# A change to a kernel

A Trainium2 kernel in Tile for eight cores. Each change is traced through the code before it is run; then its result is given, and at the end why.

## The inputs

From the reference program:

~~~python
kernel_name = 'mk_xattn_ffn_d1_seqx_r8_8c8be4'
~~~

The reference program's inputs, by name, type and shape, before any split over the cores:

~~~text
x: bfloat16 [4, 256, 256]
ctx_2048: bfloat16 [4, 256, 256]
mask_Bx1xS2_ff0: bfloat16 [4, 1, 256]
L0_ffn_gate_w: bfloat16 [16, 256]
L0_ffn_w1: bfloat16 [16, 176, 256]
L0_ffn_w2: bfloat16 [16, 256, 176]
L0_ffn_w3: bfloat16 [16, 176, 256]
L0_ffn_sw1: bfloat16 [352, 256]
L0_ffn_sw2: bfloat16 [256, 352]
L0_ffn_sw3: bfloat16 [352, 256]
~~~

## The kernel

This version passes the check below.

~~~python
import concourse.bass as bass
from concourse import mybir
from concourse.libnrt import PhysicalAddress, get_dma_mask_from_physical, logical_to_physical_core_id
from concourse.masks import make_identity
F32 = mybir.dt.float32
BF16 = mybir.dt.bfloat16
I16 = mybir.dt.int16
ALU = mybir.AluOpType
ACTF = mybir.ActivationFunctionType
AX = mybir.AxisListType
ENG = mybir.EngineType
ALL8 = ("core_a", "core_b", "hbm")
INTER = 176
UNIT = 352
PAD = 384 - UNIT
NU = 9
SH = 8
REST = UNIT - 8 * PAD
def input_shard_spec():
    return {
        "x": (("core_a", "core_b"), "hbm", None),
        "ctx_2048": (("core_a", "core_b"), None, None),
        "mask_Bx1xS2_ff0": (("core_a", "core_b"), None, None),
        "L0_ffn_w1": (ALL8, None, None),
        "L0_ffn_w2": (ALL8, None, None),
        "L0_ffn_w3": (ALL8, None, None),
    }
def kernel(tc, ins, outs):
    nc = tc.nc
    x, ctx, mask = ins["x"], ins["ctx_2048"], ins["mask_Bx1xS2_ff0"]
    out = outs[0]
    groups = [list(range(8))]
    V, S, G, T = nc.vector, nc.scalar, nc.gpsimd, nc.tensor
    with tc.sbuf_pool(name="cst", bufs=1) as cp, \
            tc.psum_pool(name="ps", bufs=5) as pp, tc.psum_pool(name="ph", bufs=2) as ph, \
            tc.psum_pool(name="py", bufs=1) as py, \
            tc.manual_schedule(engines={ENG.PE, ENG.Activation, ENG.DVE, ENG.Pool, ENG.SP}):
        def ct(shape, dt, name):
            return cp.tile(shape, dt, name=name)
        def ps(shape, dt, name):
            return pp.tile(shape, dt, name=name, tag="ps")
        def pt(shape, dt, name):
            return ph.tile(shape, dt, name=name, tag="ph")
        x_sb = ct([128, 256], BF16, "x_sb")
        c_sb = ct([128, 2, 256], BF16, "c_sb")
        mk = ct([128, 256], BF16, "mk")
        gw = ct([16, 256], BF16, "gw")
        w2n = ct([128, 2, 384], BF16, "w2n")
        sw2n = ct([128, 2, REST], BF16, "sw2n")
        nat = {}
        def load_up(nm, w, t=None):
            if t is None:
                t = ct([88, 4, 256], BF16, nm + "n")
            nc.sync.dma_start(out=t[:], in_=w.rearrange("(c p) d -> p c d", p=88))
            nat[nm] = t
        sw2 = ins["L0_ffn_sw2"].rearrange("(h p) i -> p h i", p=128)
        nc.sync.dma_start(out=x_sb[:], in_=x.rearrange("b s d -> (b s) d"))
        for h in range(2):
            nc.sync.dma_start(out=c_sb[:, h], in_=ctx[0, h * 128:(h + 1) * 128, :])
        S.preload_act_table(ACTF.Silu)
        load_up("w1", ins["L0_ffn_w1"].rearrange("e i d -> (e i) d"))
        load_up("w3", ins["L0_ffn_w3"].rearrange("e i d -> (e i) d"))
        pid = nc.scalar.partition_id()
        nc.scalar.dma_start(out=w2n[:, :, UNIT:384], in_=sw2[:, :, bass.ds(pid * PAD, PAD)])
        load_up("sw1", ins["L0_ffn_sw1"])
        nc.scalar.dma_start(out=gw[:], in_=ins["L0_ffn_gate_w"][:, :])
        nc.scalar.dma_start(out=mk[:], in_=mask[0, 0:1, :].broadcast_to([128, 256]))
        nat_sw3 = ct([88, 4, 256], BF16, "sw3n")
        idf = ct([128, 128], F32, "idf")
        idb = ct([128, 128], BF16, "idb")
        one = ct([1, 128], F32, "one")
        mhalf = ct([128, 1], F32, "mhalf")
        am = {c: ct([1, 1], F32, "am" + c) for c in "xc"}
        ama = {c: ct([1, 9, 1], F32, "ama" + c) for c in "xc"}
        W1 = ct([128, NU, 2, UNIT], BF16, "W1")
        W3 = ct([128, NU, 2, UNIT], BF16, "W3")
        W2 = ct([128, NU, 3, 256], BF16, "W2")
        my1 = ct([128, 2, UNIT], BF16, "my1")
        my3 = ct([128, 2, UNIT], BF16, "my3")
        my2 = ct([128, 3, 256], BF16, "my2")
        fin = ct([128, 256], BF16, "fin")
        every = ct([128, 8, 256], BF16, "every")
        h_all = ct([128, NU, 384], BF16, "h_all")
        s_all = ct([128, NU, UNIT], BF16, "s_all")
        make_identity(nc, idf[:])
        make_identity(nc, idb[:])
        V.memset(mhalf[:], -0.5)
        V.memset(one[:], 1.0 / 448.0)
        for c in "xc":
            V.memset(ama[c][:, 8, :], 1e-12)
        V.memset(every[:], 0.0)
        with tc.collective(replica_groups=groups, sems=6,
                           shared_outs=[ama["x"][:, 0:8], ama["c"][:, 0:8], W1[:, 0:8], W3[:, 0:8], W2[:, 0:8], every[:]]) as cc:
            s_ax, s_ac, s_w1, s_w3, s_w2, s_out = cc.sems
            s_am = {"x": s_ax, "c": s_ac}
            def up_t(nm, p=None, ks=(0, 1)):
                if p is None:
                    p = ps([128, 2, UNIT], BF16, "wt")
                for k in ks:
                    for c in range(4):
                        T.transpose(p[:, k, c * 88:(c + 1) * 88], nat[nm][:, c, k * 128:(k + 1) * 128], idb[0:88, 0:88])
                return p
            def share(dst, src, sem):
                cc.remote_dma_broadcast_einops(dst[:, 0:8].rearrange("p r k i -> p r (k i)"), src[:].rearrange("p k i -> p (k i)"),
                                               remote_sem=sem, repeat="R p f -> S p R f")
            def send_max(c):
                cc.remote_dma_broadcast_einops(ama[c][:, 0:8], am[c][:], remote_sem=s_am[c], repeat="R p f -> S p R f")
            warm = pt([128, 512], F32, "warm")
            cf = c_sb[:].rearrange("p h n -> p (h n)")
            def busy(n, cols=512):
                for _ in range(n):
                    T.matmul(warm[:, 0:cols], idb[:], idb[:] if cols == 128 else cf[:, 0:cols], start=True, stop=True)
            busy(16, 128)
            st = ct([128, 6], F32, "st")
            mv = ct([128, 2], F32, "mv")
            ve = ct([128, 1], F32, "ve")
            rstd = ct([128, 1], F32, "rstd")
            xc = ct([128, 256], F32, "xc")
            xn = ct([128, 256], F32, "xn")
            rm = ct([128, 1], F32, "rm")
            cm = ct([128, 2], F32, "cm")
            cmm = ct([128, 1], F32, "cmm")
            xa = ct([128, 1], F32, "xa")
            def late_w2(e):
                nc.sync.dma_start(out=w2n[:, :, e * INTER:(e + 1) * INTER], in_=ins["L0_ffn_w2"][e, :, :].rearrange("(h p) i -> p h i", p=128))
            V.bn_stats(st[:], x_sb[:])
            V.tensor_reduce(cm[:, 0:1], c_sb[:, 0], AX.X, ALU.max, apply_absolute_value=True)
            V.bn_aggr(mv[:], st[:])
            V.tensor_reduce(cm[:, 1:2], c_sb[:, 1], AX.X, ALU.max, apply_absolute_value=True)
            V.tensor_scalar(ve[:], mv[:, 1:2], 1e-5, None, ALU.add)
            V.tensor_tensor(cmm[:], cm[:, 0:1], cm[:, 1:2], ALU.max)
            G.tensor_tensor(rstd[:], ve[:], mhalf[:], ALU.pow)
            V.tensor_scalar(xc[:], x_sb[:], mv[:, 0:1], None, ALU.subtract)
            G.tensor_reduce(am["c"][:], cmm[:], AX.C, ALU.max)
            send_max("c")
            V.memset(w2n[0:1, 0, 0:UNIT], 0.0)
            late_w2(0)
            late_w2(1)
            V.tensor_reduce(rm[:], xc[:], AX.X, ALU.max, apply_absolute_value=True)
            V.memset(nat_sw3[0:1, 0, 0:2], 0.0)
            load_up("sw3", ins["L0_ffn_sw3"], nat_sw3)
            nc.sync.dma_start(out=sw2n[:], in_=sw2[:, :, 8 * PAD:UNIT])
            G.tensor_tensor(xa[:], rm[:], rstd[:], ALU.mult)
            G.tensor_reduce(am["x"][:], xa[:], AX.C, ALU.max)
            send_max("x")
            S.mul(xn[:], xc[:], rstd[:])
            p1 = up_t("w1")
            S.copy(my1[:], p1[:])
            share(W1, my1, s_w1)
            gwf = ct([16, 256], F32, "gwf")
            xm = ct([128, 256], F32, "xm")
            G.tensor_copy(gwf[:], gw[:])
            G.tensor_tensor(xm[:], x_sb[:], mk[:], ALU.add)
            amp, amx, sc = {}, {}, {}
            inv = ct([128, 1], F32, "inv")
            def spread(c):
                cc.wait_inc(s_am[c], 16, acquire=[ama[c][:, 0:8]])
                amp[c] = pt([128, 9], F32, "amp" + c)
                T.matmul(amp[c][:], one[:], ama[c][:, :, 0], start=True, stop=True)
                amx[c], sc[c] = ct([128, 1], F32, "amx" + c), ct([128, 1], F32, "sc" + c)
            def amax(c):
                V.tensor_reduce(amx[c][:], amp[c][:], AX.X, ALU.max)
            def scale(c):
                V.reciprocal(sc[c][:], amx[c][:])
            p3 = up_t("w3", None, (0,))
            xnT = py.tile([128, 256], F32, name="xnT", tag="py")
            for k in range(2):
                T.transpose(xnT[:, k * 128:(k + 1) * 128], xn[:, k * 128:(k + 1) * 128], idf[:])
            xnS = ct([128, 256], F32, "xnS")
            S.copy(xnS[:], xnT[:])
            spread("c")
            up_t("w3", p3, (1,))
            spread("x")
            q1 = up_t("sw1")
            qx = ct([128, 256], BF16, "qx")
            qc = ct([128, 512], BF16, "qc")
            vx, vmx, mx, yx = (ct([128, 256], BF16, n) for n in ("vx", "vmx", "mx", "yx"))
            vc, vmc, mc, yc = (ct([128, 512], BF16, n) for n in ("vc", "vmc", "mc", "yc"))
            xsx = ct([128, 256], F32, "xsx")
            xsc = ct([128, 512], F32, "xsc")
            h0, h1 = slice(0, 256), slice(256, 512)
            def floor_(vm, v):
                V.tensor_scalar(vm, v, 2.0 ** -6, 16.0, ALU.max, ALU.mult)
            def magic(m, vm):
                V.tensor_scalar(m.bitcast(I16), vm.bitcast(I16), 0x7F80, 0x0040, ALU.bitwise_and, ALU.bitwise_or)
            def add(y, xs, m):
                V.scalar_tensor_tensor(y, xs, -448.0, m, ALU.max, ALU.add)
            amax("c")
            scale("c")
            S.activation(vc[:, h1], cf[:, h1], ACTF.Abs, scale=sc["c"][:])
            S.activation(vc[:, h0], cf[:, h0], ACTF.Abs, scale=sc["c"][:])
            V.tensor_scalar(xsc[:], cf, sc["c"][:], 448.0, ALU.mult, ALU.min)
            floor_(vmc[:, h1], vc[:, h1])
            amax("x")
            magic(mc[:, h1], vmc[:, h1])
            scale("x")
            S.activation(vx[:], xnS[:], ACTF.Abs, scale=sc["x"][:])
            floor_(vmc[:, h0], vc[:, h0])
            add(yc[:, h1], xsc[:, h1], mc[:, h1])
            G.tensor_tensor(qc[:, h1], yc[:, h1], mc[:, h1], ALU.subtract)
            magic(mc[:, h0], vmc[:, h0])
            V.tensor_scalar(xsx[:], xnS[:], sc["x"][:], 448.0, ALU.mult, ALU.min)
            add(yc[:, h0], xsc[:, h0], mc[:, h0])
            G.tensor_tensor(qc[:, h0], yc[:, h0], mc[:, h0], ALU.subtract)
            floor_(vmx[:], vx[:])
            V.tensor_tensor(inv[:], amx["x"][:], amx["c"][:], ALU.mult)
            magic(mx[:], vmx[:])
            add(yx[:], xsx[:], mx[:])
            V.tensor_tensor(qx[:], yx[:], mx[:], ALU.subtract)
            S.copy(my3[:], p3[:])
            share(W3, my3, s_w3)
            S.copy(W1[:, SH], q1[:])
            q3 = up_t("sw3")
            V.tensor_copy(W3[:, SH], q3[:])
            gwp = pt([128, 2, 16], F32, "gwp")
            for k in range(2):
                T.transpose(gwp[:, k, :], gwf[:, k * 128:(k + 1) * 128], idf[0:16, 0:16])
            gwT = ct([128, 2, 16], F32, "gwT")
            S.mul(gwT[:], gwp[:], 0.5)
            p2 = ps([128, 3, 256], BF16, "wt")
            for c in range(3):
                for hh in range(2):
                    T.transpose(p2[:, c, hh * 128:(hh + 1) * 128], w2n[:, hh, c * 128:(c + 1) * 128], idb[:])
            S.copy(my2[:], p2[:])
            share(W2, my2, s_w2)
            at = ps([128, 256], F32, "at")
            for k in range(2):
                T.matmul(at[:], qx[:, k * 128:(k + 1) * 128], qc[:, k * 256:(k + 1) * 256], start=k == 0, stop=k == 1)
            x1 = ct([128, 256], F32, "x1")
            rsum = ct([128, 1], F32, "rsum")
            V.scalar_tensor_tensor(x1[:], at[:], inv[:], xm[:], ALU.mult, ALU.add, accum_out=rsum[:])
            busy(2)
            busy(1, 256)
            st2 = ct([128, 6], F32, "st2")
            mv2 = ct([128, 2], F32, "mv2")
            ve2 = ct([128, 1], F32, "ve2")
            rs2 = ct([128, 1], F32, "rs2")
            tf = ct([128, 256], F32, "tf")
            tT = ct([128, 2, 128], BF16, "tT")
            tTf = ct([128, 2, 128], F32, "tTf")
            V.tensor_scalar(tf[:], x1[:], 256.0, rsum[:], ALU.mult, ALU.subtract)
            V.bn_stats(st2[:], x1[:])
            tpf = [ps([128, 128], F32, f"tpf{k}") for k in range(2)]
            for k in range(2):
                T.transpose(tpf[k][:], tf[:, k * 128:(k + 1) * 128], idf[:])
            busy(1)
            for k in range(2):
                S.copy(tT[:, k, :], tpf[k][:])
            V.bn_aggr(mv2[:], st2[:])
            V.tensor_scalar(ve2[:], mv2[:, 1:2], 1e-5, 65536.0, ALU.add, ALU.mult)
            G.tensor_tensor(rs2[:], ve2[:], mhalf[:], ALU.pow)
            for k in range(2):
                V.tensor_copy(tTf[:, k, :], tpf[k][:])
            q2 = pt([128, 256], BF16, "q2")
            for hh in range(2):
                T.transpose(q2[0:REST, hh * 128:(hh + 1) * 128], sw2n[:, hh, :], idb[:])
            V.tensor_copy(W2[0:REST, SH, 0, :], q2[0:REST, :])
            cc.wait_inc(s_w1, 16, acquire=[W1[:, 0:8]])
            cc.wait_inc(s_w3, 16, acquire=[W3[:, 0:8]])
            cc.wait_inc(s_w2, 16, acquire=[W2[:, 0:8]])
            hT = {}
            done = []
            def chunks(u):
                return ((0, REST),) if u == SH else tuple((c, 128) for c in range(3))
            def mm_a(u):
                a = ps([128, UNIT], F32, "a")
                for k in range(2):
                    T.matmul(a[:], tT[:, k, :], W1[:, u, k, :], start=k == 0, stop=k == 1)
                S.activation(s_all[:, u, :], a[:], ACTF.Silu, scale=rs2[:])
            def mm_b(u, b=None):
                if b is None:
                    b = ps([128, UNIT], F32, "b")
                for k in range(2):
                    T.matmul(b[:], tT[:, k, :], W3[:, u, k, :], start=k == 0, stop=k == 1)
                return b
            def gate(u, b):
                for e in range(2):
                    c = slice(e * INTER, (e + 1) * INTER)
                    V.scalar_tensor_tensor(h_all[:, u, c], b[:, c], g[:, 2 * u + e:2 * u + e + 1], s_all[:, u, c], ALU.mult, ALU.mult)
            def gate_shared(b):
                n = 8 * PAD
                V.scalar_tensor_tensor(h_all[:, 0:8, UNIT:384], b[:, 0:n].rearrange("p (r c) -> p r c", r=8), rs2[:],
                                       s_all[:, SH, 0:n].rearrange("p (r c) -> p r c", r=8), ALU.mult, ALU.mult)
                V.scalar_tensor_tensor(h_all[:, SH, 0:REST], b[:, n:UNIT], rs2[:], s_all[:, SH, n:UNIT], ALU.mult, ALU.mult)
            def tr(u):
                hp = pt([128, 3, 128], BF16, "hp")
                hT[u] = ct([128, 3, 128], BF16, f"hT{u}")
                for c, n in chunks(u):
                    T.transpose(hp[0:n, c, :], h_all[:, u, c * 128:c * 128 + n], idb[:])
                if u == SH:
                    S.copy(hT[u][0:REST, 0, :], hp[0:REST, 0, :])
                else:
                    S.copy(hT[u][:], hp[:])
            def mm_y(u):
                done.append(u)
                for c, n in chunks(u):
                    T.matmul(yp[:], hT[u][0:n, c, :], W2[0:n, u, c, :], start=len(done) == 1 and c == 0,
                             stop=len(done) == NU and c == chunks(u)[-1][0])
            m8 = ct([128, 8], F32, "m8")
            d = ct([128, 16], F32, "d")
            th = ct([128, 16], F32, "th")
            den = ct([128, 16], F32, "den")
            ex = ct([128, 16], F32, "ex")
            sm = ct([128, 1], F32, "sm")
            gm = ct([128, 16], F32, "gm")
            g = ct([128, 16], F32, "g")
            mm_a(SH)
            mm_a(0)
            lgp = pt([128, 16], F32, "lgp")
            for k in range(2):
                T.matmul(lgp[:], tTf[:, k, :], gwT[:, k, :], start=k == 0, stop=k == 1)
            V.max(m8[:], lgp[:])
            V.tensor_scalar(d[:], lgp[:], m8[:, 0:1], None, ALU.subtract)
            S.activation(th[:], d[:], ACTF.Tanh, scale=rs2[:])
            bs = mm_b(SH)
            gate_shared(bs)
            V.tensor_scalar(den[:], th[:], -1.0, 1.0, ALU.mult, ALU.add)
            V.reciprocal(den[:], den[:])
            V.scalar_tensor_tensor(ex[:], th[:], 1.0, den[:], ALU.add, ALU.mult, accum_out=sm[:])
            V.scalar_tensor_tensor(gm[:], lgp[:], m8[:, 1:2], ex[:], ALU.is_ge, ALU.mult)
            V.reciprocal(sm[:], sm[:])
            V.tensor_scalar(g[:], gm[:], sm[:], rs2[:], ALU.mult, ALU.mult)
            for u in range(1, 6):
                mm_a(u)
            b0 = mm_b(0, py.tile([128, UNIT], F32, name="b0", tag="py"))
            gate(0, b0)
            mm_a(6)
            b1 = mm_b(1)
            gate(1, b1)
            tr(SH)
            mm_a(7)
            yp = py.tile([128, 256], F32, name="yp", tag="py")
            after = {5: [("y", SH)], 6: [("y", 0)], 7: [("y", 1), ("t", 6), ("y", 2), ("y", 3), ("t", 7)] + [("y", u) for u in range(4, 8)]}
            for u in range(2, 8):
                gate(u, mm_b(u))
                tr(u - 2)
                for kind, v in after.get(u, ()):
                    (mm_y if kind == "y" else tr)(v)
            V.tensor_tensor(fin[:], yp[:], x1[:], ALU.add)
            for arm in tc.SwitchCoreId([ENG.Pool]):
                node, rank = arm.node_id_4, arm.logical % 8
                first = arm.logical - rank
                def phys(r):
                    return logical_to_physical_core_id(first + r, node, trn_type="TRN2")
                to = PhysicalAddress.from_phys(phys(0), node_id=node)
                cc.remote_dma(every[:, rank, :], fin[:], remote_sem=s_out, pid=to.pnc, routing_id=to.rid,
                              dma_engine_mask=get_dma_mask_from_physical(phys(rank), phys(0)))
                if rank == 0:
                    total = sum(get_dma_mask_from_physical(phys(r), phys(0)).bit_count() for r in range(8))
                    cc.wait_inc(s_out, total, acquire=[every[:]])
        nc.sync.dma_start(out=out.rearrange("b s d -> (b s) d").rearrange("(r p) f -> p r f", p=128), in_=every[:])
~~~

## The check

Each version is built for the chip and then run in the instruction-level simulator with its race detector on. The run must end, and the outputs must be finite and agree with the reference within bounds. A version can fail by a data race, a semaphore race, a deadlock, NaN or inf, wrong values, a read of memory that it has not written, or a refusal by the build. The simulator fills memory that was never written with NaN and refuses most reads of bytes that still belong to an earlier tile. Tile gives a tile its slot at its first write; tiles of one tag take their slots in the order in which the code first writes them, while other ready work may be reordered; a deadlock over slots is found when the kernel is built. The race detector takes semaphore waits and drains, with what follows from them, as order. Queue order serves between TensorE's matmuls and transposes, except in the row-tile case below; on another engine it does not order a compute instruction's write after an earlier compute instruction's read, whatever the distance. It also counts as data races, when nothing orders them, two engines on one PSUM bank and 32-partition quadrant, reads included; two matmuls from different row tiles of one tiling mode into one bank and quadrant; and two Pool instructions in which different Q7 cores both read or both write the same 16 partitions, the cores being counted from each operand's start partition. A wait on an engine's compute instruction covers its earlier compute instructions. Most reads of SBUF or PSUM bytes last written under another tensor's name are refused, padding included.

## Change 1, to the kernel above

~~~diff
--- before.py
+++ after.py
@@ -129,11 +129,11 @@
             V.tensor_reduce(cm[:, 1:2], c_sb[:, 1], AX.X, ALU.max, apply_absolute_value=True)
             V.tensor_scalar(ve[:], mv[:, 1:2], 1e-5, None, ALU.add)
             V.tensor_tensor(cmm[:], cm[:, 0:1], cm[:, 1:2], ALU.max)
-            G.tensor_tensor(rstd[:], ve[:], mhalf[:], ALU.pow)
+            V.memset(w2n[0:1, 0, INTER - 2:INTER + 2], 0.0)
             V.tensor_scalar(xc[:], x_sb[:], mv[:, 0:1], None, ALU.subtract)
             G.tensor_reduce(am["c"][:], cmm[:], AX.C, ALU.max)
             send_max("c")
-            V.memset(w2n[0:1, 0, 0:UNIT], 0.0)
+            G.tensor_tensor(rstd[:], ve[:], mhalf[:], ALU.pow)
             late_w2(0)
             late_w2(1)
             V.tensor_reduce(rm[:], xc[:], AX.X, ALU.max, apply_absolute_value=True)
@@ -179,10 +179,10 @@
             xsx = ct([128, 256], F32, "xsx")
             xsc = ct([128, 512], F32, "xsc")
             h0, h1 = slice(0, 256), slice(256, 512)
-            def floor_(vm, v):
-                V.tensor_scalar(vm, v, 2.0 ** -6, 16.0, ALU.max, ALU.mult)
-            def magic(m, vm):
-                V.tensor_scalar(m.bitcast(I16), vm.bitcast(I16), 0x7F80, 0x0040, ALU.bitwise_and, ALU.bitwise_or)
+            def floor_(vm, v, e=V):
+                e.tensor_scalar(vm, v, 2.0 ** -6, 16.0, ALU.max, ALU.mult)
+            def magic(m, vm, e=V):
+                e.tensor_scalar(m.bitcast(I16), vm.bitcast(I16), 0x7F80, 0x0040, ALU.bitwise_and, ALU.bitwise_or)
             def add(y, xs, m):
                 V.scalar_tensor_tensor(y, xs, -448.0, m, ALU.max, ALU.add)
             amax("c")
@@ -190,23 +190,23 @@
             S.activation(vc[:, h1], cf[:, h1], ACTF.Abs, scale=sc["c"][:])
             S.activation(vc[:, h0], cf[:, h0], ACTF.Abs, scale=sc["c"][:])
             V.tensor_scalar(xsc[:], cf, sc["c"][:], 448.0, ALU.mult, ALU.min)
+            amax("x")
             floor_(vmc[:, h1], vc[:, h1])
-            amax("x")
+            floor_(vmc[:, h0], vc[:, h0], G)
             magic(mc[:, h1], vmc[:, h1])
+            magic(mc[:, h0], vmc[:, h0], G)
             scale("x")
             S.activation(vx[:], xnS[:], ACTF.Abs, scale=sc["x"][:])
-            floor_(vmc[:, h0], vc[:, h0])
             add(yc[:, h1], xsc[:, h1], mc[:, h1])
             G.tensor_tensor(qc[:, h1], yc[:, h1], mc[:, h1], ALU.subtract)
-            magic(mc[:, h0], vmc[:, h0])
             V.tensor_scalar(xsx[:], xnS[:], sc["x"][:], 448.0, ALU.mult, ALU.min)
             add(yc[:, h0], xsc[:, h0], mc[:, h0])
             G.tensor_tensor(qc[:, h0], yc[:, h0], mc[:, h0], ALU.subtract)
             floor_(vmx[:], vx[:])
-            V.tensor_tensor(inv[:], amx["x"][:], amx["c"][:], ALU.mult)
             magic(mx[:], vmx[:])
             add(yx[:], xsx[:], mx[:])
             V.tensor_tensor(qx[:], yx[:], mx[:], ALU.subtract)
+            V.tensor_tensor(inv[:], amx["x"][:], amx["c"][:], ALU.mult)
             S.copy(my3[:], p3[:])
             share(W3, my3, s_w3)
             S.copy(W1[:, SH], q1[:])
@@ -224,13 +224,13 @@
             S.copy(my2[:], p2[:])
             share(W2, my2, s_w2)
             at = ps([128, 256], F32, "at")
-            for k in range(2):
-                T.matmul(at[:], qx[:, k * 128:(k + 1) * 128], qc[:, k * 256:(k + 1) * 256], start=k == 0, stop=k == 1)
+            for k in (1, 0):
+                T.matmul(at[:], qx[:, k * 128:(k + 1) * 128], qc[:, k * 256:(k + 1) * 256], start=k == 1, stop=k == 0)
             x1 = ct([128, 256], F32, "x1")
             rsum = ct([128, 1], F32, "rsum")
             V.scalar_tensor_tensor(x1[:], at[:], inv[:], xm[:], ALU.mult, ALU.add, accum_out=rsum[:])
             busy(2)
-            busy(1, 256)
+            busy(1, 384)
             st2 = ct([128, 6], F32, "st2")
             mv2 = ct([128, 2], F32, "mv2")
             ve2 = ct([128, 1], F32, "ve2")
@@ -251,10 +251,6 @@
             G.tensor_tensor(rs2[:], ve2[:], mhalf[:], ALU.pow)
             for k in range(2):
                 V.tensor_copy(tTf[:, k, :], tpf[k][:])
-            q2 = pt([128, 256], BF16, "q2")
-            for hh in range(2):
-                T.transpose(q2[0:REST, hh * 128:(hh + 1) * 128], sw2n[:, hh, :], idb[:])
-            V.tensor_copy(W2[0:REST, SH, 0, :], q2[0:REST, :])
             cc.wait_inc(s_w1, 16, acquire=[W1[:, 0:8]])
             cc.wait_inc(s_w3, 16, acquire=[W3[:, 0:8]])
             cc.wait_inc(s_w2, 16, acquire=[W2[:, 0:8]])
@@ -306,11 +302,15 @@
             g = ct([128, 16], F32, "g")
             mm_a(SH)
             mm_a(0)
+            q2 = pt([128, 256], BF16, "q2")
+            for hh in range(2):
+                T.transpose(q2[0:REST, hh * 128:(hh + 1) * 128], sw2n[:, hh, :], idb[:])
             lgp = pt([128, 16], F32, "lgp")
             for k in range(2):
                 T.matmul(lgp[:], tTf[:, k, :], gwT[:, k, :], start=k == 0, stop=k == 1)
             V.max(m8[:], lgp[:])
             V.tensor_scalar(d[:], lgp[:], m8[:, 0:1], None, ALU.subtract)
+            V.tensor_copy(W2[0:REST, SH, 0, :], q2[0:REST, :])
             S.activation(th[:], d[:], ACTF.Tanh, scale=rs2[:])
             bs = mm_b(SH)
             gate_shared(bs)
~~~

### Trace

**Step 1. The hunks in order.**
- Hunk 1: the Pool `pow` into `rstd` moves behind the `am["c"]` reduce and `send_max("c")`. The DVE memset of `w2n` moves earlier and shrinks from columns 0:352 to `INTER - 2:INTER + 2`, which is 174:178.
- Hunk 2: `floor_` and `magic` take an engine argument.
- Hunk 3: `amax("x")` moves before `floor_` of h1. The h0 `floor_` and `magic` go to Pool (`vc`, `vmc`, `mc`). `inv` moves behind `qx`.
- Hunk 4: the `at` accumulation runs k = 1, then 0. `busy(1, 256)` becomes `busy(1, 384)`.
- Hunks 5 and 6: `q2` (tag "ph", 2 slots) and its copy to `W2[0:REST, SH, 0, :]` move behind `mm_a(0)`. The copy follows `V.max` and the `d` instruction.

**Step 2. Does the smaller memset leave bytes of `w2n` unwritten?** The loads write `w2n[:, :, e * INTER:(e + 1) * INTER]`: columns 0:176 for e = 0 and 176:352 for e = 1, on all 128 partitions and both h. The scalar DMA writes `UNIT:384`. Together these cover 0:384, and the zeros at 174:178 are overwritten. Columns 174 and 175 overlap load 0, while 176 and 177 overlap load 1, so each load has a write-after-write dependency on the memset that Tile tracks. The `p2` transposes read after all of them. An SBUF operand of four bf16 elements starting at byte 348 of its row is element-aligned. There are no NaN bytes and no unordered pair here.

**Step 3. Is `rstd` still produced before its readers?** The readers are `G.tensor_tensor(xa[:], rm[:], rstd[:], ALU.mult)` and `S.mul(xn[:], xc[:], rstd[:])`, both later in the text. The inputs `ve` and `mhalf` are written before. New Pool order: reduce `am["c"]`, its send, `pow`, `xa`, reduce `am["x"]`. The reduce writes partition 0 of `am["c"]`, while `pow` writes `rstd`, a different tile. Every operand starts at partition 0, so core k serves partitions 16k to 16k+15 in `pow` and `xa` alike. The reduce reads `cmm`, which no neighbour writes. The reads of `cmm` and `ve` touch separate tiles. Whether different Q7 cores meet on the same 16 partitions closes on the operand start partitions; `rstd` against its readers closes on the dependencies that Tile tracks.

**Step 4. Is the Pool quantisation legal?** `floor_(vmc[:, h0], vc[:, h0], G)` has SBUF bf16 input and output with two immediates. Neither operand is in PSUM, the memory which the Trainium skill forbids to GpSimd. `magic(mc[:, h0], vmc[:, h0], G)` is an int16 `tensor_scalar` with `bitwise_and`, then `bitwise_or`, on Pool. The page on the Vector engine's raw-bit mode describes bitwise work for DVE only; for GpSimd the Trainium skill does not say whether 16-bit bitwise operations are allowed. No printed line closes this, so it stays the open risk of a build refusal.

**Step 5. If it is allowed, are the values the same?** `floor_` takes max(v, 2^-6) and then times 16. Both keep a bf16 number a bf16 number, so the engine's rounding does not enter. The bit operations keep the exponent field (0x7F80) and set bit 0x0040, which gives 1.5 times a power of two. That is independent of engine if the bits pass raw. The views are both int16, input and output, as on DVE. A difference could come only from the legality question in step 4.

**Step 6. Are the Pool h0 accesses ordered with their neighbours?** `vc[:, h0]` is written by ScalarE and read by Pool: a cross-engine dependency, for which Tile generates the semaphore. `vmc[:, h0]` goes Pool to Pool with equal start partitions, so each core reads what it wrote, and the tracked read-after-write gets whatever wait is required. DVE writes `vmc[:, h1]` and `mc[:, h1]`, columns 256:512, disjoint from 0:256. `add(yc[:, h0], xsc[:, h0], mc[:, h0])` on DVE waits for Pool `magic`. The `bitcast` keeps the tensor, and bytes stay under their own name.

**Step 7. Can the Pool and DVE queues wait in a circle?** Pool order: floor h0, magic h0, qc h1, qc h0. DVE order: xsc, amax x, floor h1, magic h1, scale x, add h1, xsx, add h0, floor x and so on. Pool's first two need only ScalarE's `vc[:, h0]`. `qc[:, h1]` needs add h1, which needs nothing from Pool's quantisation. Add h0 needs magic h0, already ahead in Pool's queue. There is no cycle.

`amax("x")` now stands in front of floor h1. It needs `spread("x")`, which needs the s_ax wait, fed by `send_max("x")`, whose producers `xa` and the reduce stand far earlier. It also needs a "ph" slot, examined next.

**Step 8. The "ph" tag up to `gwp`.** `warm` holds one slot from `busy(16, 128)` to the later `busy(1)`. `amp["c"]` takes the other. `amp["x"]` needs it back, and `amax("c")`, the first DVE reader of `amp`, releases it without depending on `amp["x"]`. `gwp` then follows `amax("x")`, now released earlier. That is sound.

**Step 9. The "ph" tag from `q2` on.** `q2` is first written after `mm_a(0)`. By then `gwp` has been read by `S.mul(gwT[:], gwp[:], 0.5)` and `warm` had its last write at `busy(1)`, so both slots are free. `q2` takes one, `lgp` the other. DVE runs `V.max`, `d`, then the copy out of `q2`. Neither of the first two needs `q2`'s slot, since `lgp` has its own. The next tile is `hp` of `tr(SH)`, after `gate(1, b1)`. Before that the copy has released `q2`, and `gm`, the last reader of `lgp`, stands before `g`, which `gate(0)` needs. So both slots are free again. `q2` and `lgp` lie in different banks, which leaves no PE write on the bank DVE is reading.

**Step 10. Does the late `W2[0:REST, SH, 0, :]` copy meet its reader and the broadcast?** REST is 352 − 256 = 96. The reader is `mm_y(SH)` at u = 5, much later. Remote writes land in `W2[:, 0:8]`, and SH = 8 is outside that range. The `s_w2` wait remains where it was, with no increment removed. The `q2` transposes read `sw2n[:, hh, :]`, loaded in full early on, and write 96 partitions that the copy reads exactly.

**Step 11. Accumulation, `inv` and `busy`.** For k = 1: `start` true, qx 128:256 with qc 256:512. For k = 0: `stop` true, qx 0:128 with qc 0:256. The first matmul issued clears the bits and the second adds, with halves paired correctly. The sum of two fp32 terms is unchanged by order. `inv` is written before `V.scalar_tensor_tensor(x1[:], at[:], inv[:], ...)`, and `amx` of both kinds is older. `cf[:, 0:384]` lies within 512 columns, and 384 fp32 columns take 1,536 bytes of a 2 KiB bank; `warm` is still live there.

**Step 12. Weighing.** No unordered access, slot cycle or unwritten byte was found. What remains is the bitwise int16 `tensor_scalar` on Pool, a possible build refusal that would come before anything else. The riskiest new access for a pass is DVE's read of `mc[:, h0]` written by Pool, closed by the tracked dependency into `add(yc[:, h0], xsc[:, h0], mc[:, h0])`. The forecast is a pass, with refusal by the build as the main alternative.

Verdict before the run: it passes the check (chance of passing: 70 in 100).

### Result

The version was refused by the build.

~~~text
AssertionError: tensor_scalar on nc.gpsimd: op0=bitwise_and and op1=bitwise_or must each be one of bypass, add, subtract, mult, max, min, is_equal, is_gt, is_ge, is_le, is_lt, the Pool engine's TENSOR_SCALAR op set (neuron-cc: NCC_IXCG966 "Instruction engine check failed (Pool)"; a bit-vector op pair is a Vector-engine-only form there, NCC_IBIR766). not_equal and the bit-vector ops run on nc.vector.tensor_scalar; divide, pow, mod and abs_max on neither engine's tensor_scalar
~~~

## Trying a fix

Step 4 found it: the refused pair `bitwise_and`/`bitwise_or` is `magic(mc[:, h0], vmc[:, h0], G)`, outside Pool's TENSOR_SCALAR set. The repair needs that call on DVE; `floor_`'s `max` and `mult` are listed, so it stays on Pool. The other `magic` calls already use DVE.

~~~diff
--- before.py
+++ after.py
@@ -195,5 +195,5 @@
             floor_(vmc[:, h0], vc[:, h0], G)
             magic(mc[:, h1], vmc[:, h1])
-            magic(mc[:, h0], vmc[:, h0], G)
+            magic(mc[:, h0], vmc[:, h0])
             scale("x")
             S.activation(vx[:], xnS[:], ACTF.Abs, scale=sc["x"][:])
~~~

Only the allowed `max`/`mult` pair remains as a Pool `tensor_scalar`. DVE now waits for Pool's h0 `floor_`, which needs only ScalarE's `vc[:, h0]` and nothing from later DVE work, so no circle closes. Tile tracks the `vmc` dependency across engines. The remaining risk is a fault hidden behind the refusal, in the moved `q2` or the Pool order; none shows in the code, so a pass is likely. Chance of passing: 90 in 100.

The patched version passed the check.

The pass confirms that the build's refusal is gone and that the check finds no second fault behind it; the patched version was not run on a chip. The patch cures the fault and keeps `floor_` on Pool. It gives up `magic` of h0 there, and DVE now waits for Pool's `floor_` before `scale("x")`. The place after the `qc[:, h1]` subtract, as before the change, would put that wait later. The `e=V` of `magic` is left unused.

## Why change 1 failed

The deciding rule comes from the message: Pool's `tensor_scalar` takes bypass, add, subtract, mult, max, min and the listed comparisons, and a bit-vector pair is a Vector-engine form. The op set is checked while the kernel is built, so nothing was simulated. Before the change `magic` had no engine argument and always issued on `V`, which protected all its calls.

On a chip. The build refuses this version, so no program exists and nothing reaches a chip.

The trace in hindsight. Step 4 met the deciding line, found nothing to close it and left it as the open risk. Step 12 then forecast a pass at 70 in 100, in effect assuming that Pool accepts the op pair.

The printed code gave a reason for doubt: before the change every bitwise call ran on `V`. The Trainium skill's Vector page on scalar operands describes bit-vector mode as that engine's, and its GPSIMD page says that the ordinary elementwise path computes in fp32, with an exact 32-bit integer add as the exception it names. Both were reasons for a lower chance.

Step 4 was right to keep its doubt for `magic`. It cleared `floor_` by memory space and immediates without asking about its ops; the message's list settles that `max` and `mult` are allowed.

Steps 2, 9 and 10, on columns 174:178, the two "ph" slots and REST = 96, hold on recount, and the patched version's pass agrees with them.

To carry over. When a change moves a `tensor_scalar` from `nc.vector` to `nc.gpsimd`, check each op against Pool's set: max and mult are in it, the bit-vector ops are not. A question of whether an engine takes an op, left open by every line at hand, should weigh on the forecast.
